# A change to a kernel

A Trainium2 kernel in raw Bass. Each change is traced through the code before it is run; then its result is given, and at the end why.

## The inputs

The reference program's inputs, by name, type and shape:

~~~text
r_dense_x: float32 [2048, 128]
ids: int32 [2048, 26]
tbl_0: float32 [12500, 128]
tbl_1: float32 [1250, 128]
tbl_2: float32 [12500, 128]
tbl_3: float32 [125000, 128]
tbl_4: float32 [12500, 128]
tbl_5: float32 [12500, 128]
tbl_6: float32 [1000, 128]
tbl_7: float32 [12500, 128]
tbl_8: float32 [1000, 128]
tbl_9: float32 [1250, 128]
tbl_10: float32 [12500, 128]
tbl_11: float32 [1000, 128]
tbl_12: float32 [1000, 128]
tbl_13: float32 [1000, 128]
tbl_14: float32 [1000, 128]
tbl_15: float32 [1250, 128]
tbl_16: float32 [1250, 128]
tbl_17: float32 [1250, 128]
tbl_18: float32 [1250, 128]
tbl_19: float32 [1250, 128]
tbl_20: float32 [1250, 128]
tbl_21: float32 [1000, 128]
tbl_22: float32 [1000, 128]
tbl_23: float32 [1250, 128]
tbl_24: float32 [1000, 128]
tbl_25: float32 [1000, 128]
W_top1: float32 [479, 512]
b_top1: float32 [512]
W_top2: float32 [512, 256]
b_top2: float32 [256]
W_top3: float32 [256, 1]
~~~

## The kernel

This version passes the check below.

~~~python
from contextlib import ExitStack
import numpy as np
import concourse.bass as bass
from concourse import mybir
from concourse.alu_op_type import AluOpType as ALU
ACT = mybir.ActivationFunctionType
F32 = mybir.dt.float32
F32R = mybir.dt.float32r
I32 = mybir.dt.int32
P = 128
B = 2048
D = 128
F = 26
TILES = B // P
CT = 2
CHUNKS = TILES // CT
CS = CT * P
Q = 32
QUADS = P // Q
ONE_HOT = [6, 8, 11, 12, 13, 14, 21, 22, 24, 25]
GATHERED = [f for f in range(F) if f not in ONE_HOT]
NO, NG = len(ONE_HOT), len(GATHERED)
ROWS = 1000
KT = 8
assert ROWS <= KT * P
DENSE = 26
ORDER = GATHERED + [DENSE] + ONE_HOT
NF = F + 1
GROUP = 4
GROUPS = [list(range(g, min(g + GROUP, NG))) for g in range(0, NG, GROUP)]
NGR = len(GROUPS)
GS = NF - 1
ROW_BUFS = 3
PK = (NF - 1) // 2
PAIRS = PK * NF
ZT = [(s, min(P, PAIRS - s)) for s in range(0, PAIRS, P)]
NZ = len(ZT)
FULL = sum(n == P for _, n in ZT)
H1, H2 = 512, 256
T1, T2 = H1 // P, H2 // P
MLP_USES = T1 + T2 + 1
RING = 16
UNITS = NO * KT
HALF = NO // 2
AHEAD = RING // KT
assert UNITS % RING == 0 and PAIRS == NF * (NF - 1) // 2 and AHEAD == 2 and KT % 2 == 0
TURNS = [("T", t, g) for t in range(CT) for g in range(NGR)]
FIRST = [("L", 0), TURNS[0], ("L", 1), TURNS[1], ("L", 2), ("L", 3), TURNS[2], ("L", 4), ("L", 5), TURNS[3],
         ("L", 6), ("L", 7), TURNS[4], ("L", 8), TURNS[5], ("L", 9), TURNS[6], TURNS[7]]
STEADY = [("L", 0), ("L", 1), ("L", 2), ("L", 3), ("L", 4), ("L", 5), TURNS[0], ("L", 6), TURNS[1], ("L", 7), TURNS[2],
          ("L", 8), TURNS[3], ("L", 9), TURNS[4], TURNS[5], TURNS[6], TURNS[7]]
BANKS = 4
PARTS = 4
NU = len(STEADY)
assert NU == len(FIRST) == NO + CT * NGR
def use(c, what):
    order = FIRST if c == 0 else STEADY
    return c * NU + order.index(what)
def build(nc, t_, out):
    ctx = ExitStack()
    with ctx:
        def sb(name, shape, dt=F32):
            return ctx.enter_context(nc.sbuf_tensor(name, shape, dt))
        def pb(name, shape):
            return ctx.enter_context(nc.psum_tensor(name, shape, F32))
        def sem(name):
            return ctx.enter_context(nc.semaphore(name))
        gather_ids = sb("gather_ids", [P, TILES, NG], I32)
        rows = [sb(f"rows{b}", [P, NG, D]) for b in range(ROW_BUFS)]
        xt = sb("xt", [P, CS, NF])
        dense_x = sb("dense_x", [P, CS])
        ids = [sb(f"ids{h}", [P, HALF, CS], I32) for h in range(2)]
        ids_from = sb("ids_from", [P, NO, CS])
        onehot = sb("onehot", [P, RING, CS], F32R)
        table = sb("table", [P, NO, 2, KT, D], F32R)
        first_i = sb("first_i", [P, 1], I32)
        first = sb("first", [P, 1])
        ident = sb("ident", [P, P])
        lower = sb("lower", [P, PK, PK])
        zs = sb("zs", [P, GS, Q])
        packed = [sb(f"packed{t}", [P, PK, NF]) for t in range(CT)]
        zt = sb("zt", [P, NZ + 1, CS])
        h1 = sb("h1", [P, T1, CS])
        h2 = sb("h2", [P, T2, CS])
        w1 = sb("w1", [P, NZ + 1, H1])
        w2 = sb("w2", [P, T1, H2])
        cols = sb("cols", [P, T1 + T2 + T2])
        y = sb("y", [P, TILES])
        raw = [b[:, a:a + n, :].rearrange("p a s -> p (a s)").rearrange("p (k d) -> p k d", k=KT)
               for b, a, n in ((h1, 0, T1), (zt, 0, NZ + 1), (w1, 0, 2), (w1, 2, 2), (w2, 0, T1))]
        RAWS = len(raw)
        ps_tr = [pb(f"ps_tr{i}", [P, 512]) for i in range(BANKS)]
        ps_gram = pb("ps_gram", [P, Q, Q])
        ps_mlp = pb("ps_mlp", [P, 512])
        ps_zt = pb("ps_zt", [P, 512])
        s_gids = sem("s_gids")
        s_ids = [sem(f"s_ids{h}") for h in range(2)]
        s_from = sem("s_from")
        s_densex = sem("s_densex")
        s_densez = sem("s_densez")
        s_rows = [[sem(f"s_rows{b}_{g}") for g in range(NGR)] for b in range(ROW_BUFS)]
        s_raw = [sem(f"s_raw{j}") for j in range(NO)]
        s_w = sem("s_w")
        s_cols = sem("s_cols")
        s_out = sem("s_out")
        s_ident = sem("s_ident")
        s_const = sem("s_const")
        s_first = sem("s_first")
        s_high = sem("s_high")
        s_low = sem("s_low")
        s_unit = sem("s_unit")
        s_unit_used = sem("s_unit_used")
        s_tr = sem("s_tr")
        s_evac = sem("s_evac")
        s_xdense = sem("s_xdense")
        s_gram = sem("s_gram")
        s_zero = sem("s_zero")
        s_zs = sem("s_zs")
        s_pack1 = sem("s_pack1")
        s_packed = sem("s_packed")
        s_ztps = sem("s_ztps")
        s_zt = sem("s_zt")
        s_mlp = sem("s_mlp")
        s_act = sem("s_act")
        s_carrier = {e: sem(f"s_carrier_{e}") for e in ("dve", "pool", "sp")}
        def bank(c, what):
            return ps_tr[use(c, what) % BANKS]
        def mlp_bank(n):
            return (ps_mlp, ps_zt)[n % 2]
        block = ctx.enter_context(nc.Block())
        @block.sync
        def _(sp):
            def load_ids(c, h):
                if c > 0:
                    sp.wait_ge(s_from, (c - 1) * 2 + h + 1)
                    sp.sem_inc(s_carrier["sp"], 1)
                sp.dma_start(ids[h][:, :, :].rearrange("p a s -> p (a s)"),
                             t_["ids_onehot"][c * 2 + h:c * 2 + h + 1, :].to_broadcast([P, HALF * CS])
                             ).then_inc(s_ids[h], 16)
            def load_dense_x(c):
                if c > 0:
                    sp.wait_ge(s_xdense, c)
                    sp.sem_inc(s_carrier["sp"], 1)
                sp.dma_start(dense_x[:, :], t_["dense"][:, c * CS:(c + 1) * CS]).then_inc(s_densex, 16)
            def load_dense_z(c):
                if c > 0:
                    sp.wait_ge(s_mlp, (c - 1) * MLP_USES + T1)
                    sp.sem_inc(s_carrier["sp"], 1)
                sp.dma_start(zt[:, NZ, :], t_["dense"][:, c * CS:(c + 1) * CS]).then_inc(s_densez, 16)
            def load_raw(j):
                if j >= RAWS:
                    sp.wait_ge(s_low, j - RAWS + 1)
                sp.dma_start(raw[j % RAWS][:, :, :], t_[f"tbl_{ONE_HOT[j]}"].rearrange("(p k) d -> p k d", k=KT)
                             ).then_inc(s_raw[j], 16)
            sp.dma_start(gather_ids[:, :, :], t_["ids_gather"].rearrange("p (t f) -> p t f", t=TILES)).then_inc(s_gids, 16)
            load_ids(0, 0)
            for j in range(3):
                load_raw(j)
            load_ids(0, 1)
            for j in range(3, NO):
                load_raw(j)
            load_dense_x(0)
            for h in range(2):
                load_ids(1, h)
            sp.dma_start(cols[:, :], t_["cols"]).then_inc(s_cols, 16)
            sp.wait_ge(s_low, NO)
            load_dense_z(0)
            sp.dma_start(w1[:, 0:FULL, :], t_["w1"][0:FULL * P, :].rearrange("(k p) n -> p k n", p=P)).then_inc(s_w, 16)
            sp.dma_start(w1[0:ZT[-1][1], FULL, :], t_["w1"][FULL * P:PAIRS, :]).then_inc(s_w, 16)
            sp.dma_start(w1[:, NZ, :], t_["w1"][PAIRS:PAIRS + D, :]).then_inc(s_w, 16)
            sp.dma_start(w2[:, :, :], t_["W_top2"].rearrange("(k p) n -> p k n", p=P)).then_inc(s_w, 16)
            load_dense_x(1)
            for c in range(1, CHUNKS):
                if c + 1 < CHUNKS:
                    for h in range(2):
                        load_ids(c + 1, h)
                    load_dense_x(c + 1)
                load_dense_z(c)
            sp.wait_ge(s_act, (CHUNKS + 1) * MLP_USES)
            sp.dma_start(out.rearrange("(p t) o -> p (t o)", t=TILES), y[:, :]).then_inc(s_out, 16)
            sp.wait_ge(s_out, 16)
        @block.gpsimd
        def _(pool):
            def gather(n, g):
                if n >= ROW_BUFS:
                    pool.wait_ge(s_tr, (n - ROW_BUFS) * NGR + g + 1)
                    pool.sem_inc(s_carrier["pool"], 1)
                for r in GROUPS[g]:
                    pool.indirect_dma_start(
                        rows[n % ROW_BUFS][:, r, :], None, t_[f"tbl_{GATHERED[r]}"],
                        bass.IndirectOffsetOnAxis(ap=gather_ids[:, n, r:r + 1], axis=0)
                    ).then_inc(s_rows[n % ROW_BUFS][g], 16)
            pool.iota(first_i[:, :], pattern=[[0, 1]], base=0, channel_multiplier=-KT).then_inc(s_const, 1)
            pool.memset(ident[:, :], 0.0).then_inc(s_ident, 1)
            pool.memset(lower[:, :, :], 1.0).then_inc(s_const, 1)
            pool.wait_ge(s_ident, 1)
            pool.affine_select(out=ident[:, :], in_=ident[:, :], compare_op=ALU.not_equal, fill=1.0,
                               base=0, pattern=[[-1, P]], channel_multiplier=1).then_inc(s_ident, 1)
            pool.wait_ge(s_const, 2)
            pool.affine_select(out=lower[:, :, :], in_=lower[:, :, :], compare_op=ALU.is_gt, fill=0.0,
                               base=1, pattern=[[1, PK], [-1, PK]], channel_multiplier=0).then_inc(s_const, 1)
            pool.wait_ge(s_gids, 16)
            for n in range(TILES):
                for g in range(NGR):
                    gather(n, g)
        @block.vector
        def _(dve):
            def make_units(c, lo, hi):
                for u in range(lo, hi):
                    j, k = divmod(u, KT)
                    if u % (HALF * KT) == 0:
                        dve.wait_ge(s_from, c * 2 + (j // HALF + 1))
                    if u % 2 == 0 and c * UNITS + u >= RING:
                        dve.wait_ge(s_unit_used, (c * UNITS + u - RING) // 2 + 1)
                    nc.vector.tensor_scalar(onehot[:, u % RING, :], ids_from[:, j, :],
                                            float(k), None, ALU.is_equal).then_inc(s_unit, 1)
            def pack(c, t):
                dve.wait_ge(s_gram, c * CT + t + 1)
                if c * CT + t > 0:
                    dve.wait_ge(s_packed, c * CT + t)
                    dve.sem_inc(s_carrier["dve"], 1)
                nc.vector.transpose(zs[:, :, :], ps_gram[:, :, 0:GS].rearrange("p s g -> p g s")).then_inc(s_zs, 1)
                dve.wait_ge(s_zs, c * CT + t + 1)
                if c > 0:
                    dve.wait_ge(s_ztps, (c - 1) * CT + t + 1)
                nc.vector.tensor_copy(packed[t][:, :, :], zs[:, GS - 1:GS - 1 - PK:-1, NF - 1::-1][:, :, 0:NF]
                                      ).then_inc(s_pack1, 1)
                dve.wait_ge(s_pack1, c * CT + t + 1)
                dve.sem_inc(s_carrier["dve"], 1)
                nc.vector.copy_predicated(packed[t][:, :, 0:PK], lower[:, :, :].bitcast(I32), zs[:, 0:PK, 0:PK]
                                          ).then_inc(s_packed, 1)
            nc.vector.memset(ps_gram[:, :, :], 0.0).then_inc(s_zero, 1)
            dve.wait_ge(s_const, 1)
            nc.vector.tensor_copy(first[:, :], first_i[:, :]).then_inc(s_first, 1)
            for j in range(NO):
                dve.wait_ge(s_high, j + 1)
                nc.vector.tensor_tensor(table[:, j, 1, :, :], raw[j % RAWS][:, :, :],
                                        table[:, j, 0, :, :].bitcast(F32), ALU.subtract).then_inc(s_low, 1)
                make_units(0, j * KT, (j + 1) * KT)
            dve.wait_ge(s_const, 3)
            for c in range(CHUNKS - 1):
                if c > 0:
                    make_units(c, HALF * KT, UNITS)
                make_units(c + 1, 0, RING)
                pack(c, 0)
                make_units(c + 1, RING, HALF * KT)
                pack(c, 1)
            make_units(CHUNKS - 1, HALF * KT, UNITS)
            for t in range(CT):
                pack(CHUNKS - 1, t)
        @block.scalar
        def _(act):
            def high(j):
                act.wait_ge(s_raw[j], 16)
                nc.scalar.copy(table[:, j, 0, :, :], raw[j % RAWS][:, :, :]).then_inc(s_high, 1)
            def shift_ids(c, h):
                act.wait_ge(s_ids[h], (c + 1) * 16)
                if c > 0:
                    act.wait_ge(s_unit, (c - 1) * UNITS + (h + 1) * (HALF * KT))
                nc.scalar.activation(ids_from[:, h * HALF:(h + 1) * HALF, :], ids[h][:, :, :], ACT.Identity,
                                     bias=first[:, :]).then_inc(s_from, 1)
            def evac_table(c, j):
                act.wait_ge(s_unit_used, (c * UNITS + (j + 1) * KT) // 2)
                nc.scalar.copy(xt[:, :, NG + 1 + j], bank(c, ("L", j))[:, 0:CS]).then_inc(s_evac, 1)
            def evac_dense(c):
                act.wait_ge(s_densex, (c + 1) * 16)
                nc.scalar.copy(xt[:, :, NG], dense_x[:, :]).then_inc(s_xdense, 1)
            def evac_group(c, t, g):
                act.wait_ge(s_tr, (c * CT + t) * NGR + g + 1)
                n, a = len(GROUPS[g]), GROUPS[g][0]
                nc.scalar.copy(xt[:, t * P:(t + 1) * P, a:a + n].rearrange("p s f -> p f s"),
                               bank(c, ("T", t, g))[:, 0:n * P].rearrange("p (f s) -> p f s", f=n)).then_inc(s_evac, 1)
            def evac_zt(c, t):
                act.wait_ge(s_ztps, c * CT + t + 1)
                nc.scalar.copy(zt[:, 0:FULL, t * P:(t + 1) * P],
                               ps_zt[:, 0:FULL * P].rearrange("p (k s) -> p k s", k=FULL))
                nc.scalar.copy(zt[0:ZT[-1][1], FULL, t * P:(t + 1) * P],
                               ps_zt[0:ZT[-1][1], FULL * P:(FULL + 1) * P]).then_inc(s_zt, 1)
            def relu1(m, j, lo=0, n=CS):
                act.wait_ge(s_mlp, m * MLP_USES + j + 1)
                nc.scalar.activation(h1[:, j, lo:lo + n], mlp_bank(j)[:, 0:n], ACT.Relu, bias=cols[:, j:j + 1]
                                     ).then_inc(s_act, 1)
            def relu2(m, j, lo=0, n=CS):
                act.wait_ge(s_mlp, m * MLP_USES + T1 + j + 1)
                nc.scalar.activation(h2[:, j, lo:lo + n], mlp_bank(T1 + j)[:, 0:n], ACT.Relu,
                                     bias=cols[:, T1 + j:T1 + j + 1]).then_inc(s_act, 1)
            def keep_y(m, tile, n):
                act.wait_ge(s_mlp, m * MLP_USES + MLP_USES)
                nc.scalar.copy(y[:, tile:tile + n], mlp_bank(T1 + T2)[:, 0:n]).then_inc(s_act, 1)
            act.wait_ge(s_first, 1)
            shift_ids(0, 0)
            for j in range(3):
                high(j)
            shift_ids(0, 1)
            for what in FIRST:
                if what[0] == "L":
                    if what[1] + 3 < NO:
                        high(what[1] + 3)
                    evac_table(0, what[1])
                else:
                    evac_group(0, *what[1:])
                if what == ("L", 6):
                    evac_dense(0)
                    shift_ids(1, 0)
            shift_ids(1, 1)
            act.wait_ge(s_cols, 16)
            for c in range(1, CHUNKS):
                act.wait_ge(s_gram, c * CT)
                evac_table(c, 0)
                evac_zt(c - 1, 0)
                evac_table(c, 1)
                evac_dense(c)
                evac_table(c, 2)
                evac_zt(c - 1, 1)
                evac_table(c, 3)
                if c + 1 < CHUNKS:
                    shift_ids(c + 1, 0)
                evac_table(c, 4)
                evac_table(c, 5)
                evac_group(c, 0, 0)
                relu1(c - 1, 0)
                evac_table(c, 6)
                evac_group(c, 0, 1)
                evac_table(c, 7)
                evac_group(c, 0, 2)
                relu1(c - 1, 1)
                evac_table(c, 8)
                evac_group(c, 0, 3)
                evac_table(c, 9)
                if c + 1 < CHUNKS:
                    evac_group(c, 1, 0)
                    relu1(c - 1, 2)
                    shift_ids(c + 1, 1)
                    evac_group(c, 1, 1)
                    relu1(c - 1, 3)
                    evac_group(c, 1, 2)
                    relu2(c - 1, 0)
                    evac_group(c, 1, 3)
                    relu2(c - 1, 1)
                    keep_y(c - 1, (c - 1) * CT, CT)
            c = CHUNKS - 1
            relu1(c - 1, 2)
            relu1(c - 1, 3)
            evac_group(c, 1, 0)
            relu2(c - 1, 0)
            evac_group(c, 1, 1)
            relu2(c - 1, 1)
            evac_group(c, 1, 2)
            keep_y(c - 1, (c - 1) * CT, CT)
            evac_group(c, 1, 3)
            evac_zt(c, 0)
            for j in range(T1):
                relu1(c, j, 0, P)
            for j in range(T2):
                relu2(c, j, 0, P)
            evac_zt(c, 1)
            keep_y(c, c * CT, 1)
            for j in range(T1):
                relu1(c + 1, j, P, P)
            for j in range(T2):
                relu2(c + 1, j, P, P)
            keep_y(c + 1, c * CT + 1, 1)
        @block.tensor
        def _(pe):
            def bank_free(c, what):
                if use(c, what) >= BANKS:
                    pe.wait_ge(s_evac, use(c, what) - BANKS + 1)
            def lookup(c, j):
                bank_free(c, ("L", j))
                if c == 0:
                    pe.wait_ge(s_low, j + 1)
                for k in range(KT):
                    if k % 2 == 0:
                        pe.wait_ge(s_unit, c * UNITS + j * KT + k + 2)
                    for part in range(2):
                        i = nc.tensor.matmul(bank(c, ("L", j))[:, 0:CS], table[:, j, part, k, :],
                                             onehot[:, (j * KT + k) % RING, :],
                                             start=(k == 0 and part == 0), stop=(k == KT - 1 and part == 1))
                    if k % 2 == 1:
                        i.then_inc(s_unit_used, 1)
            def turn(c, t, g):
                n = c * CT + t
                bank_free(c, ("T", t, g))
                pe.wait_ge(s_rows[n % ROW_BUFS][g], (n // ROW_BUFS + 1) * (16 * len(GROUPS[g])))
                for k, r in enumerate(GROUPS[g]):
                    i = nc.tensor.transpose(bank(c, ("T", t, g))[:, k * P:(k + 1) * P], rows[n % ROW_BUFS][:, r, :],
                                            ident[:, :])
                i.then_inc(s_tr, 1)
            def gram(c, t, part):
                if part == 0:
                    pe.wait_ge(s_evac, max(use(c, ("L", NO - 1)), use(c, ("T", t, NGR - 1))) + 1)
                    pe.wait_ge(s_xdense, c + 1)
                    if c * CT + t > 0:
                        pe.wait_ge(s_zs, c * CT + t)
                    else:
                        pe.wait_ge(s_zero, 1)
                for s in range(part * (Q // PARTS), (part + 1) * (Q // PARTS)):
                    for q in range(QUADS):
                        x = t * P + q * Q + s
                        i = nc.tensor.matmul(ps_gram[q * Q:q * Q + GS, s, 0:GS], xt[:, x, 0:GS],
                                             xt[:, x, 1:NF], start=True, stop=True)
                if part == PARTS - 1:
                    i.then_inc(s_gram, 1)
            def turn_pairs(c, t):
                pe.wait_ge(s_packed, c * CT + t + 1)
                if t > 0:
                    pe.wait_ge(s_zt, c * CT + t)
                if t > 0 and c == CHUNKS - 1:
                    pe.wait_ge(s_act, c * MLP_USES + T1 + T2)
                flat = packed[t][:, :, :].rearrange("p k i -> p (k i)")
                for k, (a, n) in enumerate(ZT):
                    i = nc.tensor.transpose(ps_zt[0:n, k * P:(k + 1) * P], flat[:, a:a + n], ident[:, :])
                i.then_inc(s_ztps, 1)
            def layer1(m, j, lo=0, n=CS, tiles=None):
                if j == 0:
                    pe.wait_ge(s_zt, m * CT + CT if tiles is None else tiles)
                    pe.wait_ge(s_densez, m * 16 + 16 if tiles is None else CHUNKS * 16)
                if j >= 2:
                    pe.wait_ge(s_act, m * MLP_USES + j - 1)
                elif j == 0 and m == CHUNKS:
                    pe.wait_ge(s_act, m * MLP_USES)
                for k in range(NZ + 1):
                    r = ZT[k][1] if k < NZ else D
                    i = nc.tensor.matmul(mlp_bank(j)[:, 0:n], w1[0:r, k, j * P:(j + 1) * P], zt[0:r, k, lo:lo + n],
                                         start=(k == 0), stop=(k == NZ))
                i.then_inc(s_mlp, 1)
            def layer2(m, j, lo=0, n=CS):
                pe.wait_ge(s_act, m * MLP_USES + T1)
                for k in range(T1):
                    i = nc.tensor.matmul(mlp_bank(T1 + j)[:, 0:n], w2[:, k, j * P:(j + 1) * P], h1[:, k, lo:lo + n],
                                         start=(k == 0), stop=(k == T1 - 1))
                i.then_inc(s_mlp, 1)
            def layer3(m, lo=0, n=CS):
                pe.wait_ge(s_act, m * MLP_USES + T1 + T2)
                for t in range(n // P):
                    for k in range(T2):
                        i = nc.tensor.matmul(mlp_bank(T1 + T2)[:, t:t + 1], h2[:, k, lo + t * P:lo + (t + 1) * P],
                                             cols[:, T1 + T2 + k:T1 + T2 + k + 1], start=(k == 0), stop=(k == T2 - 1))
                i.then_inc(s_mlp, 1)
            pe.wait_ge(s_ident, 2)
            for what in FIRST[:-2]:
                if what[0] == "L":
                    lookup(0, what[1])
                else:
                    turn(0, *what[1:])
            gram(0, 0, 0)
            gram(0, 0, 1)
            turn(0, 1, 2)
            gram(0, 0, 2)
            turn(0, 1, 3)
            gram(0, 0, 3)
            lookup(1, 0)
            gram(0, 1, 0)
            lookup(1, 1)
            gram(0, 1, 1)
            lookup(1, 2)
            gram(0, 1, 2)
            lookup(1, 3)
            gram(0, 1, 3)
            pe.wait_ge(s_cols, 16)
            pe.wait_ge(s_w, 16 * 4)
            for c in range(1, CHUNKS):
                turn_pairs(c - 1, 0)
                lookup(c, 4)
                turn_pairs(c - 1, 1)
                lookup(c, 5)
                turn(c, 0, 0)
                layer1(c - 1, 0)
                lookup(c, 6)
                turn(c, 0, 1)
                lookup(c, 7)
                turn(c, 0, 2)
                layer1(c - 1, 1)
                lookup(c, 8)
                turn(c, 0, 3)
                lookup(c, 9)
                if c + 1 < CHUNKS:
                    turn(c, 1, 0)
                    layer1(c - 1, 2)
                    gram(c, 0, 0)
                    turn(c, 1, 1)
                    layer1(c - 1, 3)
                    gram(c, 0, 1)
                    turn(c, 1, 2)
                    layer2(c - 1, 0)
                    gram(c, 0, 2)
                    turn(c, 1, 3)
                    layer2(c - 1, 1)
                    gram(c, 0, 3)
                    lookup(c + 1, 0)
                    gram(c, 1, 0)
                    lookup(c + 1, 1)
                    gram(c, 1, 1)
                    layer3(c - 1)
                    lookup(c + 1, 2)
                    gram(c, 1, 2)
                    lookup(c + 1, 3)
                    gram(c, 1, 3)
            c = CHUNKS - 1
            layer1(c - 1, 2)
            gram(c, 0, 0)
            layer1(c - 1, 3)
            gram(c, 0, 1)
            turn(c, 1, 0)
            layer2(c - 1, 0)
            gram(c, 0, 2)
            turn(c, 1, 1)
            layer2(c - 1, 1)
            gram(c, 0, 3)
            turn(c, 1, 2)
            layer3(c - 1)
            turn(c, 1, 3)
            turn_pairs(c, 0)
            for j in range(T1):
                layer1(c, j, 0, P, c * CT + 1)
                gram(c, 1, j)
            for j in range(T2):
                layer2(c, j, 0, P)
            turn_pairs(c, 1)
            layer3(c, 0, P)
            for j in range(T1):
                layer1(c + 1, j, P, P, c * CT + 2)
            for j in range(T2):
                layer2(c + 1, j, P, P)
            layer3(c + 1, P, P)
def pair_row(a, b):
    f, g = min(a, b), max(a, b)
    return f * NF - f * (f + 1) // 2 + (g - f - 1)
def kernel(**inputs):
    import concourse.bacc as bacc
    from concourse.bass_utils import run_bass_kernel_spmd
    nc = bacc.Bacc("TRN2", target_bir_lowering=False, num_devices=1)
    x = {name: np.ascontiguousarray(a) for name, a in inputs.items()}
    slots = [(i, k) if i < k else (NF - 1 - i, NF - k) for k in range(1, PK + 1) for i in range(NF)]
    perm = [pair_row(ORDER[f], ORDER[g]) for f, g in slots] + list(range(PAIRS, PAIRS + D))
    arrays = {name: x[name] for name in ["W_top2"] + [f"tbl_{f}" for f in GATHERED]}
    for f in ONE_HOT:
        arrays[f"tbl_{f}"] = np.concatenate([x[f"tbl_{f}"], np.zeros((KT * P - ROWS, D), np.float32)])
    arrays["w1"] = x["W_top1"][perm]
    arrays["cols"] = np.ascontiguousarray(np.concatenate(
        [x["b_top1"].reshape(T1, P), x["b_top2"].reshape(T2, P), x["W_top3"].reshape(T2, P)]).T)
    ids = x["ids"].reshape(P, TILES, F)
    arrays["dense"] = np.ascontiguousarray(x["r_dense_x"].reshape(P, TILES, D).transpose(2, 1, 0)).reshape(D, B)
    arrays["ids_gather"] = np.ascontiguousarray(ids[:, :, GATHERED]).reshape(P, TILES * NG)
    arrays["ids_onehot"] = np.ascontiguousarray(
        ids[:, :, ONE_HOT].reshape(P, CHUNKS, CT, NO).transpose(1, 3, 2, 0)).reshape(CHUNKS * 2, HALF * CS)
    t_ = {n: nc.dram_tensor(f"in_{n}", a.shape, mybir.dt.from_np(a.dtype), kind="ExternalInput").ap()
          for n, a in arrays.items()}
    out = nc.dram_tensor("out_y", (B, 1), F32, kind="ExternalOutput").ap()
    build(nc, t_, out)
    r = run_bass_kernel_spmd(nc, [{f"in_{n}": a for n, a in arrays.items()}], core_ids=[0])
    return r.results[0]["out_y"]
~~~

## The check

Each version is built for the chip and then run in the instruction-level simulator with its race detector on. The run must end, and the outputs must be finite and agree with the reference within bounds. A version can fail by a data race, a semaphore race, a deadlock, NaN or inf, wrong values, a read of memory that it has not written, or a refusal by the build. The simulator fills memory that was never written with NaN and refuses most reads of bytes that still belong to an earlier tile.

## Change 1, to the kernel above

~~~diff
--- before.py
+++ after.py
@@ -42,20 +42,12 @@
 RING = 16
 UNITS = NO * KT
 HALF = NO // 2
-AHEAD = RING // KT
-assert UNITS % RING == 0 and PAIRS == NF * (NF - 1) // 2 and AHEAD == 2 and KT % 2 == 0
-TURNS = [("T", t, g) for t in range(CT) for g in range(NGR)]
-FIRST = [("L", 0), TURNS[0], ("L", 1), TURNS[1], ("L", 2), ("L", 3), TURNS[2], ("L", 4), ("L", 5), TURNS[3],
-         ("L", 6), ("L", 7), TURNS[4], ("L", 8), TURNS[5], ("L", 9), TURNS[6], TURNS[7]]
-STEADY = [("L", 0), ("L", 1), ("L", 2), ("L", 3), ("L", 4), ("L", 5), TURNS[0], ("L", 6), TURNS[1], ("L", 7), TURNS[2],
-          ("L", 8), TURNS[3], ("L", 9), TURNS[4], TURNS[5], TURNS[6], TURNS[7]]
-BANKS = 4
-PARTS = 4
-NU = len(STEADY)
-assert NU == len(FIRST) == NO + CT * NGR
-def use(c, what):
-    order = FIRST if c == 0 else STEADY
-    return c * NU + order.index(what)
+assert PAIRS == NF * (NF - 1) // 2 and KT % 2 == 0
+LP = NO // 2
+LB = 3
+PU = 2 * KT
+assert NO % 2 == 0 and RING == PU
+PARTS = 2
 def build(nc, t_, out):
     ctx = ExitStack()
     with ctx:
@@ -89,7 +81,8 @@
         raw = [b[:, a:a + n, :].rearrange("p a s -> p (a s)").rearrange("p (k d) -> p k d", k=KT)
                for b, a, n in ((h1, 0, T1), (zt, 0, NZ + 1), (w1, 0, 2), (w1, 2, 2), (w2, 0, T1))]
         RAWS = len(raw)
-        ps_tr = [pb(f"ps_tr{i}", [P, 512]) for i in range(BANKS)]
+        ps_lk = [pb(f"ps_lk{i}", [P, 2, CS]) for i in range(LB)]
+        ps_tr = pb("ps_tr", [P, 512])
         ps_gram = pb("ps_gram", [P, Q, Q])
         ps_mlp = pb("ps_mlp", [P, 512])
         ps_zt = pb("ps_zt", [P, 512])
@@ -111,9 +104,10 @@
         s_unit = sem("s_unit")
         s_unit_used = sem("s_unit_used")
         s_tr = sem("s_tr")
-        s_evac = sem("s_evac")
+        s_lk = sem("s_lk")
+        s_turned = sem("s_turned")
         s_xdense = sem("s_xdense")
-        s_gram = sem("s_gram")
+        s_gpart = sem("s_gpart")
         s_zero = sem("s_zero")
         s_zs = sem("s_zs")
         s_pack1 = sem("s_pack1")
@@ -123,8 +117,8 @@
         s_mlp = sem("s_mlp")
         s_act = sem("s_act")
         s_carrier = {e: sem(f"s_carrier_{e}") for e in ("dve", "pool", "sp")}
-        def bank(c, what):
-            return ps_tr[use(c, what) % BANKS]
+        def bank(c, i):
+            return ps_lk[(c * LP + i) % LB]
         def mlp_bank(n):
             return (ps_mlp, ps_zt)[n % 2]
         block = ctx.enter_context(nc.Block())
@@ -200,9 +194,14 @@
             pool.affine_select(out=lower[:, :, :], in_=lower[:, :, :], compare_op=ALU.is_gt, fill=0.0,
                                base=1, pattern=[[1, PK], [-1, PK]], channel_multiplier=0).then_inc(s_const, 1)
             pool.wait_ge(s_gids, 16)
-            for n in range(TILES):
+            for n in range(ROW_BUFS):
                 for g in range(NGR):
                     gather(n, g)
+            for n in range(ROW_BUFS, TILES):
+                for h in range(2):
+                    pool.wait_ge(s_gpart, (n - 2) * PARTS + h + 1)
+                    gather(n, 2 * h)
+                    gather(n, 2 * h + 1)
         @block.vector
         def _(dve):
             def make_units(c, lo, hi):
@@ -215,7 +214,7 @@
                     nc.vector.tensor_scalar(onehot[:, u % RING, :], ids_from[:, j, :],
                                             float(k), None, ALU.is_equal).then_inc(s_unit, 1)
             def pack(c, t):
-                dve.wait_ge(s_gram, c * CT + t + 1)
+                dve.wait_ge(s_gpart, (c * CT + t + 1) * PARTS)
                 if c * CT + t > 0:
                     dve.wait_ge(s_packed, c * CT + t)
                     dve.sem_inc(s_carrier["dve"], 1)
@@ -238,14 +237,17 @@
                                         table[:, j, 0, :, :].bitcast(F32), ALU.subtract).then_inc(s_low, 1)
                 make_units(0, j * KT, (j + 1) * KT)
             dve.wait_ge(s_const, 3)
-            for c in range(CHUNKS - 1):
-                if c > 0:
-                    make_units(c, HALF * KT, UNITS)
-                make_units(c + 1, 0, RING)
+            make_units(1, 0, 2 * PU)
+            pack(0, 0)
+            make_units(1, 2 * PU, 4 * PU)
+            pack(0, 1)
+            for c in range(1, CHUNKS - 1):
+                make_units(c, 4 * PU, UNITS)
+                make_units(c + 1, 0, 2 * PU)
                 pack(c, 0)
-                make_units(c + 1, RING, HALF * KT)
+                make_units(c + 1, 2 * PU, 4 * PU)
                 pack(c, 1)
-            make_units(CHUNKS - 1, HALF * KT, UNITS)
+            make_units(CHUNKS - 1, 4 * PU, UNITS)
             for t in range(CT):
                 pack(CHUNKS - 1, t)
         @block.scalar
@@ -259,9 +261,10 @@
                     act.wait_ge(s_unit, (c - 1) * UNITS + (h + 1) * (HALF * KT))
                 nc.scalar.activation(ids_from[:, h * HALF:(h + 1) * HALF, :], ids[h][:, :, :], ACT.Identity,
                                      bias=first[:, :]).then_inc(s_from, 1)
-            def evac_table(c, j):
-                act.wait_ge(s_unit_used, (c * UNITS + (j + 1) * KT) // 2)
-                nc.scalar.copy(xt[:, :, NG + 1 + j], bank(c, ("L", j))[:, 0:CS]).then_inc(s_evac, 1)
+            def evac_pair(c, i):
+                act.wait_ge(s_unit_used, (c * UNITS + (i + 1) * PU) // 2)
+                nc.scalar.copy(xt[:, :, NG + 1 + 2 * i:NG + 3 + 2 * i].rearrange("p s f -> p f s"), bank(c, i)[:, :, :]
+                               ).then_inc(s_lk, 1)
             def evac_dense(c):
                 act.wait_ge(s_densex, (c + 1) * 16)
                 nc.scalar.copy(xt[:, :, NG], dense_x[:, :]).then_inc(s_xdense, 1)
@@ -269,7 +272,7 @@
                 act.wait_ge(s_tr, (c * CT + t) * NGR + g + 1)
                 n, a = len(GROUPS[g]), GROUPS[g][0]
                 nc.scalar.copy(xt[:, t * P:(t + 1) * P, a:a + n].rearrange("p s f -> p f s"),
-                               bank(c, ("T", t, g))[:, 0:n * P].rearrange("p (f s) -> p f s", f=n)).then_inc(s_evac, 1)
+                               ps_tr[:, 0:n * P].rearrange("p (f s) -> p f s", f=n)).then_inc(s_turned, 1)
             def evac_zt(c, t):
                 act.wait_ge(s_ztps, c * CT + t + 1)
                 nc.scalar.copy(zt[:, 0:FULL, t * P:(t + 1) * P],
@@ -292,68 +295,73 @@
             for j in range(3):
                 high(j)
             shift_ids(0, 1)
-            for what in FIRST:
-                if what[0] == "L":
-                    if what[1] + 3 < NO:
-                        high(what[1] + 3)
-                    evac_table(0, what[1])
-                else:
-                    evac_group(0, *what[1:])
-                if what == ("L", 6):
-                    evac_dense(0)
-                    shift_ids(1, 0)
+            high(3)
+            high(4)
+            evac_pair(0, 0)
+            evac_group(0, 0, 0)
+            high(5)
+            high(6)
+            evac_pair(0, 1)
+            evac_group(0, 0, 1)
+            high(7)
+            evac_group(0, 0, 2)
+            high(8)
+            evac_pair(0, 2)
+            high(9)
+            evac_group(0, 0, 3)
+            evac_pair(0, 3)
+            shift_ids(1, 0)
+            evac_group(0, 1, 0)
+            evac_dense(0)
+            evac_pair(0, 4)
+            evac_group(0, 1, 1)
             shift_ids(1, 1)
+            evac_group(0, 1, 2)
+            evac_group(0, 1, 3)
+            act.wait_ge(s_gpart, PARTS)
+            for g in range(NGR - 1):
+                evac_group(1, 0, g)
             act.wait_ge(s_cols, 16)
             for c in range(1, CHUNKS):
-                act.wait_ge(s_gram, c * CT)
-                evac_table(c, 0)
+                act.wait_ge(s_gpart, c * CT * PARTS)
+                evac_pair(c, 0)
                 evac_zt(c - 1, 0)
-                evac_table(c, 1)
+                evac_group(c, 0, 3)
+                evac_pair(c, 1)
+                if c > 1:
+                    keep_y(c - 2, (c - 2) * CT, CT)
                 evac_dense(c)
-                evac_table(c, 2)
                 evac_zt(c - 1, 1)
-                evac_table(c, 3)
+                evac_pair(c, 2)
                 if c + 1 < CHUNKS:
                     shift_ids(c + 1, 0)
-                evac_table(c, 4)
-                evac_table(c, 5)
-                evac_group(c, 0, 0)
+                evac_pair(c, 3)
+                evac_pair(c, 4)
                 relu1(c - 1, 0)
-                evac_table(c, 6)
-                evac_group(c, 0, 1)
-                evac_table(c, 7)
-                evac_group(c, 0, 2)
+                evac_group(c, 1, 0)
                 relu1(c - 1, 1)
-                evac_table(c, 8)
-                evac_group(c, 0, 3)
-                evac_table(c, 9)
-                if c + 1 < CHUNKS:
-                    evac_group(c, 1, 0)
-                    relu1(c - 1, 2)
+                evac_group(c, 1, 1)
+                if c + 1 < CHUNKS:
                     shift_ids(c + 1, 1)
-                    evac_group(c, 1, 1)
-                    relu1(c - 1, 3)
-                    evac_group(c, 1, 2)
-                    relu2(c - 1, 0)
-                    evac_group(c, 1, 3)
+                relu1(c - 1, 2)
+                evac_group(c, 1, 2)
+                relu1(c - 1, 3)
+                evac_group(c, 1, 3)
+                relu2(c - 1, 0)
+                if c + 1 < CHUNKS:
+                    evac_group(c + 1, 0, 0)
+                    evac_group(c + 1, 0, 1)
                     relu2(c - 1, 1)
-                    keep_y(c - 1, (c - 1) * CT, CT)
+                    evac_group(c + 1, 0, 2)
             c = CHUNKS - 1
-            relu1(c - 1, 2)
-            relu1(c - 1, 3)
-            evac_group(c, 1, 0)
-            relu2(c - 1, 0)
-            evac_group(c, 1, 1)
+            evac_zt(c, 0)
             relu2(c - 1, 1)
-            evac_group(c, 1, 2)
             keep_y(c - 1, (c - 1) * CT, CT)
-            evac_group(c, 1, 3)
-            evac_zt(c, 0)
             for j in range(T1):
                 relu1(c, j, 0, P)
+            evac_zt(c, 1)
             for j in range(T2):
                 relu2(c, j, 0, P)
-            evac_zt(c, 1)
             keep_y(c, c * CT, 1)
             for j in range(T1):
                 relu1(c + 1, j, P, P)
@@ -362,33 +370,34 @@
             keep_y(c + 1, c * CT + 1, 1)
         @block.tensor
         def _(pe):
-            def bank_free(c, what):
-                if use(c, what) >= BANKS:
-                    pe.wait_ge(s_evac, use(c, what) - BANKS + 1)
-            def lookup(c, j):
-                bank_free(c, ("L", j))
-                if c == 0:
-                    pe.wait_ge(s_low, j + 1)
-                for k in range(KT):
-                    if k % 2 == 0:
-                        pe.wait_ge(s_unit, c * UNITS + j * KT + k + 2)
-                    for part in range(2):
-                        i = nc.tensor.matmul(bank(c, ("L", j))[:, 0:CS], table[:, j, part, k, :],
-                                             onehot[:, (j * KT + k) % RING, :],
-                                             start=(k == 0 and part == 0), stop=(k == KT - 1 and part == 1))
-                    if k % 2 == 1:
-                        i.then_inc(s_unit_used, 1)
+            def lookup(c, i):
+                if c * LP + i >= LB:
+                    pe.wait_ge(s_lk, c * LP + i - LB + 1)
+                for j in (2 * i, 2 * i + 1):
+                    if c == 0:
+                        pe.wait_ge(s_low, j + 1)
+                    for k in range(KT):
+                        u = j * KT + k
+                        if k % 2 == 0:
+                            pe.wait_ge(s_unit, c * UNITS + u + 2)
+                        for part in range(2):
+                            m = nc.tensor.matmul(bank(c, i)[:, j % 2, :], table[:, j, part, k, :],
+                                                 onehot[:, u % RING, :],
+                                                 start=(k == 0 and part == 0), stop=(k == KT - 1 and part == 1))
+                        if k % 2 == 1:
+                            m.then_inc(s_unit_used, 1)
             def turn(c, t, g):
                 n = c * CT + t
-                bank_free(c, ("T", t, g))
+                if n * NGR + g > 0:
+                    pe.wait_ge(s_turned, n * NGR + g)
                 pe.wait_ge(s_rows[n % ROW_BUFS][g], (n // ROW_BUFS + 1) * (16 * len(GROUPS[g])))
                 for k, r in enumerate(GROUPS[g]):
-                    i = nc.tensor.transpose(bank(c, ("T", t, g))[:, k * P:(k + 1) * P], rows[n % ROW_BUFS][:, r, :],
-                                            ident[:, :])
+                    i = nc.tensor.transpose(ps_tr[:, k * P:(k + 1) * P], rows[n % ROW_BUFS][:, r, :], ident[:, :])
                 i.then_inc(s_tr, 1)
             def gram(c, t, part):
                 if part == 0:
-                    pe.wait_ge(s_evac, max(use(c, ("L", NO - 1)), use(c, ("T", t, NGR - 1))) + 1)
+                    pe.wait_ge(s_lk, (c + 1) * LP)
+                    pe.wait_ge(s_turned, (c * CT + t + 1) * NGR)
                     pe.wait_ge(s_xdense, c + 1)
                     if c * CT + t > 0:
                         pe.wait_ge(s_zs, c * CT + t)
@@ -399,14 +408,17 @@
                         x = t * P + q * Q + s
                         i = nc.tensor.matmul(ps_gram[q * Q:q * Q + GS, s, 0:GS], xt[:, x, 0:GS],
                                              xt[:, x, 1:NF], start=True, stop=True)
-                if part == PARTS - 1:
-                    i.then_inc(s_gram, 1)
+                i.then_inc(s_gpart, 1)
             def turn_pairs(c, t):
                 pe.wait_ge(s_packed, c * CT + t + 1)
                 if t > 0:
                     pe.wait_ge(s_zt, c * CT + t)
                 if t > 0 and c == CHUNKS - 1:
-                    pe.wait_ge(s_act, c * MLP_USES + T1 + T2)
+                    pe.wait_ge(s_act, c * MLP_USES + T1)
+                elif t == 0 and c == CHUNKS - 1:
+                    pe.wait_ge(s_act, (c - 1) * MLP_USES + T1)
+                elif t == 0 and c > 0:
+                    pe.wait_ge(s_act, (c - 1) * MLP_USES + T1 + T2)
                 flat = packed[t][:, :, :].rearrange("p k i -> p (k i)")
                 for k, (a, n) in enumerate(ZT):
                     i = nc.tensor.transpose(ps_zt[0:n, k * P:(k + 1) * P], flat[:, a:a + n], ident[:, :])
@@ -417,7 +429,7 @@
                     pe.wait_ge(s_densez, m * 16 + 16 if tiles is None else CHUNKS * 16)
                 if j >= 2:
                     pe.wait_ge(s_act, m * MLP_USES + j - 1)
-                elif j == 0 and m == CHUNKS:
+                elif j == 0 and m > 0:
                     pe.wait_ge(s_act, m * MLP_USES)
                 for k in range(NZ + 1):
                     r = ZT[k][1] if k < NZ else D
@@ -426,6 +438,8 @@
                 i.then_inc(s_mlp, 1)
             def layer2(m, j, lo=0, n=CS):
                 pe.wait_ge(s_act, m * MLP_USES + T1)
+                if j == 1 and CHUNKS - 2 <= m < CHUNKS:
+                    pe.wait_ge(s_zt, CHUNKS * CT - (CHUNKS - 1 - m))
                 for k in range(T1):
                     i = nc.tensor.matmul(mlp_bank(T1 + j)[:, 0:n], w2[:, k, j * P:(j + 1) * P], h1[:, k, lo:lo + n],
                                          start=(k == 0), stop=(k == T1 - 1))
@@ -438,85 +452,72 @@
                                              cols[:, T1 + T2 + k:T1 + T2 + k + 1], start=(k == 0), stop=(k == T2 - 1))
                 i.then_inc(s_mlp, 1)
             pe.wait_ge(s_ident, 2)
-            for what in FIRST[:-2]:
-                if what[0] == "L":
-                    lookup(0, what[1])
-                else:
-                    turn(0, *what[1:])
+            lookup(0, 0)
+            turn(0, 0, 0)
+            lookup(0, 1)
+            turn(0, 0, 1)
+            turn(0, 0, 2)
+            lookup(0, 2)
+            turn(0, 0, 3)
+            lookup(0, 3)
+            turn(0, 1, 0)
+            lookup(0, 4)
+            turn(0, 1, 1)
             gram(0, 0, 0)
+            lookup(1, 0)
             gram(0, 0, 1)
             turn(0, 1, 2)
-            gram(0, 0, 2)
+            lookup(1, 1)
             turn(0, 1, 3)
-            gram(0, 0, 3)
-            lookup(1, 0)
+            lookup(1, 2)
             gram(0, 1, 0)
-            lookup(1, 1)
+            turn(1, 0, 0)
+            turn(1, 0, 1)
+            turn(1, 0, 2)
             gram(0, 1, 1)
-            lookup(1, 2)
-            gram(0, 1, 2)
-            lookup(1, 3)
-            gram(0, 1, 3)
             pe.wait_ge(s_cols, 16)
             pe.wait_ge(s_w, 16 * 4)
             for c in range(1, CHUNKS):
                 turn_pairs(c - 1, 0)
+                turn(c, 0, 3)
+                if c > 1:
+                    layer3(c - 2)
+                lookup(c, 3)
+                turn_pairs(c - 1, 1)
                 lookup(c, 4)
-                turn_pairs(c - 1, 1)
-                lookup(c, 5)
-                turn(c, 0, 0)
                 layer1(c - 1, 0)
-                lookup(c, 6)
-                turn(c, 0, 1)
-                lookup(c, 7)
-                turn(c, 0, 2)
+                gram(c, 0, 0)
+                if c + 1 < CHUNKS:
+                    lookup(c + 1, 0)
+                turn(c, 1, 0)
                 layer1(c - 1, 1)
-                lookup(c, 8)
-                turn(c, 0, 3)
-                lookup(c, 9)
-                if c + 1 < CHUNKS:
-                    turn(c, 1, 0)
-                    layer1(c - 1, 2)
-                    gram(c, 0, 0)
-                    turn(c, 1, 1)
-                    layer1(c - 1, 3)
-                    gram(c, 0, 1)
-                    turn(c, 1, 2)
-                    layer2(c - 1, 0)
-                    gram(c, 0, 2)
-                    turn(c, 1, 3)
+                turn(c, 1, 1)
+                layer1(c - 1, 2)
+                gram(c, 0, 1)
+                turn(c, 1, 2)
+                layer1(c - 1, 3)
+                turn(c, 1, 3)
+                if c + 1 < CHUNKS:
+                    lookup(c + 1, 1)
+                layer2(c - 1, 0)
+                gram(c, 1, 0)
+                if c + 1 < CHUNKS:
+                    turn(c + 1, 0, 0)
+                    lookup(c + 1, 2)
+                    turn(c + 1, 0, 1)
                     layer2(c - 1, 1)
-                    gram(c, 0, 3)
-                    lookup(c + 1, 0)
-                    gram(c, 1, 0)
-                    lookup(c + 1, 1)
+                    turn(c + 1, 0, 2)
                     gram(c, 1, 1)
-                    layer3(c - 1)
-                    lookup(c + 1, 2)
-                    gram(c, 1, 2)
-                    lookup(c + 1, 3)
-                    gram(c, 1, 3)
             c = CHUNKS - 1
-            layer1(c - 1, 2)
-            gram(c, 0, 0)
-            layer1(c - 1, 3)
-            gram(c, 0, 1)
-            turn(c, 1, 0)
-            layer2(c - 1, 0)
-            gram(c, 0, 2)
-            turn(c, 1, 1)
+            turn_pairs(c, 0)
             layer2(c - 1, 1)
-            gram(c, 0, 3)
-            turn(c, 1, 2)
+            gram(c, 1, 1)
             layer3(c - 1)
-            turn(c, 1, 3)
-            turn_pairs(c, 0)
             for j in range(T1):
                 layer1(c, j, 0, P, c * CT + 1)
-                gram(c, 1, j)
+            turn_pairs(c, 1)
             for j in range(T2):
                 layer2(c, j, 0, P)
-            turn_pairs(c, 1)
             layer3(c, 0, P)
             for j in range(T1):
                 layer1(c + 1, j, P, P, c * CT + 2)
~~~

### Trace

1. The diff, hunk by hunk.
- Constants: FIRST, STEADY, `use` and BANKS go. LP=5, LB=3, PU=16 and PARTS=2 arrive.
- PSUM: three `ps_lk` of [P,2,256] and one `ps_tr` replace four banks.
- Semaphores: `s_lk` and `s_turned` replace `s_evac`; `s_gpart` replaces `s_gram`.
- Pool: gathers for n>=3 also wait on `s_gpart`.
- DVE: `pack` waits on `s_gpart`; `make_units` ranges move.
- ACT: `evac_pair`, `evac_group` from `ps_tr`, new order.
- PE: `lookup` by pairs, new waits in `turn`, `gram`, `turn_pairs`, `layer1` and `layer2`, new order.

2. Space and operands. Each `ps_lk` is 2*256*4 = 2048 bytes, one bank. Banks: 3 + 1 + 2 (`ps_gram`, 4096 bytes) + 1 + 1 = 8, exactly full. SBUF is unchanged. `evac_pair` writes `xt` columns 17+2i and 18+2i viewed as [P,2,256], matching the source; i=4 ends at column 26 of 27. ScalarE may read PSUM. No removed name is still used.

3. Does the odd table's `start=True` damage the even half of the bank? Per the Trainium skill's PSUM page, the flag clears bits over the bank, not data. The even group has issued its last matmul by then, and nothing accumulates there afterwards. Both sums survive.

4. Lookup bank reuse. `pe.wait_ge(s_lk, c * LP + i - LB + 1)`: index 3 waits 1, index 5 waits 3, index 39 waits 37. Each value is the evacuation of index-3. `evac_pair` waits `(c*80+(i+1)*16)//2`: 8 for (0,0), 48 for (1,0), 320 for (7,4), the full pair. No reader and writer share a bank.

5. `ps_tr` has one bank. `turn` waits `s_turned >= n*NGR+g`, so every earlier turn is evacuated; ACT waits `s_tr` at that value plus one. PE and ACT issue turns in the same order: n=0, n=1, then (1,0,0..2), then (c,0,3), (c,1,0..3), (c+1,0,0..2). All 64 occur, with n=14 g=0..2 issued in iteration 6.

6. `xt` overwrites. Table, dense and tile-1 columns of chunk c are written after `act.wait_ge(s_gpart, c * CT * PARTS)`, when all grams of c-1 are done. The early writes `evac_group(c + 1, 0, g)` touch tile 0 while gram(c,1) reads tile 1. Is gram(c,0,1) finished? Its matmuls precede turn(c+1,0,0) on PE, and the TensorE page states that matmuls complete in program order, so that turn's `s_tr` covers them. At warm-up `s_gpart >= 2` also says it. Disjoint x ranges cover the rest.

7. Gram inputs. gram(c,0,0) waits `s_lk >= 5(c+1)`, `s_turned >= 4(2c+1)`, `s_xdense` and `s_zs >= 2c`. For c=0 it is 5, 4, 1 and `s_zero`. gram(c,1,0) waits `s_turned >= 8c+8` and `s_zs >= 2c+1`. `pack` waits for both parts, (n+1)*2, before reading `ps_gram`. Producers and consumers alternate correctly.

8. Pool waits. n=3 waits 3 then 4, which are gram tile 1; n=15 waits 27 and 28, tile 13. Could a turn need a gather that waits for a later gram? turn(c+1,0,0) has n=2c+2 and needs grams through tile 2c, whose gram(c,0,1) is earlier on PE. turn(c,1,0) needs tile 2c-1, also earlier. `s_tr` still guards the row slots. No cycle.

9. Warm-up progress. DVE `make_units(1,0,32)` at u=30 waits `s_unit_used >= (110-16)/2+1 = 48`, meaning lookup(1,0) complete; PE issues it before gram(0,0,1), so pack(0,0) is reachable. Then u=62 waits 64, lookup(1,2) complete; PE issues it before gram(0,1,0), and its bank wait is `s_lk >= 5`. u=40 needs `s_from >= 4`, given by shift_ids(1,1) after evac_group(0,1,1), which waits on nothing later. ACT's high(4) to high(9) precede the pairs needing them, and loads wait `s_low` counts from earlier tables. This start-up completes.

10. Middle trip c=3. PE lookup(3,3) waits `s_lk >= 16`, evac_pair(3,0), first on ACT after gpart 12. Its units 48..63 exist. lookup(3,4) waits 17, and its units are the first after pack(2,1). keep_y(1) on ACT waits layer3(1), which PE places after turn(3,0,3); ACT has evacuated that turn's predecessors. gram(3,0,0) needs `s_lk >= 20`, before relu1(2,0) on ACT. lookup(4,0) lets DVE reach pack(3,0), and gram(3,0,1) follows. ACT's shift_ids(4,1) waits `s_unit >= 320`, reached before pack(3,0). gram(3,1,0) waits `s_zs >= 7`; lookup(4,2) uses units made after pack(3,0). layer2(2,1) and turn(4,0,2) match ACT's order. SP loads ids(4) before waiting on `s_mlp` 18, so neither shift starves. No cycle appears.

11. `ps_zt` and `ps_mlp`. turn_pairs(c,0) waits `s_act >= (c-1)*7+6`, relu2(c-1,1), the last odd reader. turn_pairs(c,1) waits for the first evac_zt. layer1(m,0) waits `s_zt >= 2m+2` and `s_act >= 7m`; that frees ps_mlp after keep_y(m-1) and ps_zt before j=1. j=2,3 wait on relu1(j-2). layer2 waits on all four relu1; layer3 waits on both relu2. Sequence numbers in `s_mlp` keep the order 4,2,1 although layer3(c-2) now sits in trip c. `h1`, `h2` and `zt` overwrites follow later PE completions, so their old readers have ended.

12. Tail, c=7. turn_pairs(7,0) waits `s_act >= 46`, relu1(6,3), since layer2(6,1) has not written yet. ACT runs evac_zt(7,0), raising `s_zt` to 15; layer2(6,1) waits `16-1=15` before reusing ps_zt. layer3(6) waits 48. layer1(7,0) waits `s_zt` 15 and `s_act` 49; densez load 8 waits `s_mlp` 46, met. turn_pairs(7,1) waits 53, relu1(7,3); ACT's next item is evac_zt(7,1). layer2(7,1) waits `s_zt >= 16`. layer3(7) waits 55. layer1(8,0) waits 56, and the final DMA waits 63 = 9*7. pack(7,1) needs gpart 32, supplied by gram(7,1,1) before layer3(6). The tail agrees on all engines.

13. Semaphore races. `s_gpart` has one incrementing engine, PE; `s_lk` and `s_turned` only ACT. Row semaphores still wait for full group counts, 16*4, with the next round behind `s_tr`. Each value names one event.

14. Weighing. No fault was found. The riskiest new access is the early `evac_group(c + 1, 0, g)` into `xt` tile 0, closed by `i.then_inc(s_tr, 1)` on a transpose issued after gram(c,0,1); next is the ps_zt sharing in the tail, closed by the `s_zt` wait in layer2. The forecast is a pass.

Verdict before the run: it passes the check (chance of passing: 90 in 100).

### Result

The version passed the check. It also gave the right result on a Trainium2 chip.

## Why change 1 passed

A near version failed with a data race:

~~~text
PsumBankConflict: PSUM bank conflict (core 0): PE WRITE(ps_zt) and the earlier Activation READ(ps_zt) both use PSUM bank 7, partitions 0-31, and nothing orders them: the earlier instruction is Activation instruction #56 and engine PE is only synchronized with Activation instructions through #55.
Prior Instruction I-2344 : ACT Activation wait:S[s_mlp]>=6 out=[dt.float32@h2_set+256:[[512, 128], [1, 256]]] in=[dt.float32@ps_zt_set:[[512, 128], [1, 256]], dt.float32@cols_set+5:[[8, 128], [1, 1]], 1, 0] func=ActivationFunctionType.Relu  update:S[s_act]++1
[cut]
~~~

From that version to this one:

~~~diff
--- before.py
+++ after.py
@@ -416,4 +416,8 @@
                 if t > 0 and c == CHUNKS - 1:
                     pe.wait_ge(s_act, c * MLP_USES + T1)
+                elif t == 0 and c == CHUNKS - 1:
+                    pe.wait_ge(s_act, (c - 1) * MLP_USES + T1)
+                elif t == 0 and c > 0:
+                    pe.wait_ge(s_act, (c - 1) * MLP_USES + T1 + T2)
                 flat = packed[t][:, :, :].rearrange("p k i -> p (k i)")
                 for k, (a, n) in enumerate(ZT):
@@ -435,6 +439,6 @@
             def layer2(m, j, lo=0, n=CS):
                 pe.wait_ge(s_act, m * MLP_USES + T1)
-                if m == CHUNKS - 1:
-                    pe.wait_ge(s_zt, CHUNKS * CT)
+                if j == 1 and CHUNKS - 2 <= m < CHUNKS:
+                    pe.wait_ge(s_zt, CHUNKS * CT - (CHUNKS - 1 - m))
                 for k in range(T1):
                     i = nc.tensor.matmul(mlp_bank(T1 + j)[:, 0:n], w2[:, k, j * P:(j + 1) * P], h1[:, k, lo:lo + n],
~~~

The easiest place to break is `ps_zt`, which holds both pair transposes and the odd MLP outputs. PE issues `turn_pairs(1, 0)` in trip c=2. The bank's last reader before it is `relu2(0, 1)`, the sixth `s_act` increment. The line `pe.wait_ge(s_act, (c - 1) * MLP_USES + T1 + T2)` gives 0*7+4+2 = 6 and orders the two.

The near version lacks that branch. The message names the reader: wait `S[s_mlp]>=6`, output `h2_set+256`, so `relu2(0, 1)`, Activation #56. The PE write is likely `turn_pairs(1, 0)`. The last ACT item PE had waited for is likely `evac_group(2, 0, 1)`, #55, through the `s_turned` wait in `turn(2, 0, 2)`; ACT runs it just before `relu2(0, 1)`.

In the tail, PE issues `turn_pairs(7, 0)` before `layer2(6, 1)`, and both write `ps_zt`. Now `layer2(6, 1)` waits `s_zt >= 16-1 = 15`, so `evac_zt(7, 0)` has read the pairs. The near version waited on `s_zt` only for m=7, leaving that pair unordered too; not run, since the report stops at the first conflict.

The PSUM page gives the deciding rule: two engines on one bank and quadrant at once collide, so accesses are guarded by semaphore. The message applies it.

The trace in hindsight. The forecast was right. Step 11 decided it: it names `s_act >= (c-1)*7+6` as `relu2(c-1,1)`, the last odd reader, which is the pair the near version left open. Step 12 closes the tail with `16-1=15` and 46 = 6*7+4. Step 14 ranks the `xt` tile 0 write above the `ps_zt` sharing and mentions the latter only for the tail, while the near version's fault lies in a middle trip; step 11 had already covered it. The run confirms that the start-up and steady orders of steps 9 and 10 finish without deadlock, and the chip run gave the right result.

To carry over. When pair transposes and MLP outputs share one PSUM bank and the PE order moves, find for each new PE write the last ACT read of that bank and the wait that reaches its count, in a middle trip and in the tail separately.
